# A change to a kernel

A Trainium2 kernel in Tile for eight cores. Each change is traced through the code before it is run; then its result is given, and at the end why.

## The inputs

From the reference program:

~~~python
kernel_name = 'mk_seq_preln_d1_jaxref_r4_aba6a8'
~~~

The reference program's inputs, by name, type and shape, before any split over the cores:

~~~text
L0_attn_x: bfloat16 [8, 1024, 256]
L0_attn_gamma: bfloat16 [256]
L0_attn_Wq: bfloat16 [256, 1024]
L0_attn_Wkv: bfloat16 [256, 2048]
L0_attn_W_bilinear: bfloat16 [16, 64, 64]
L0_attn_Wo: bfloat16 [1024, 256]
L0_ffn_ln1_g: bfloat16 [256]
L0_ffn_ln1_b: bfloat16 [256]
L0_ffn_w1: bfloat16 [1024, 256]
L0_ffn_b1: bfloat16 [1024]
L0_ffn_ln2_g: bfloat16 [1024]
L0_ffn_ln2_b: bfloat16 [1024]
L0_ffn_w2: bfloat16 [256, 1024]
L0_ffn_b2: bfloat16 [256]
~~~

## The kernel

This version passes the check below.

~~~python
import numpy as np
import concourse.bass as bass
import concourse.tile as tile
from concourse import mybir
FP32 = mybir.dt.float32
FP16 = mybir.dt.float16
BF16 = mybir.dt.bfloat16
ACT = mybir.ActivationFunctionType
ALU = mybir.AluOpType
AX = mybir.AxisListType
N = 1024
DIM = 256
NT = 8
NP = 8
EPS = 1e-5
def input_shard_spec():
    return {"L0_attn_x": (("core_a", "core_b", "hbm"), None, None)}
def _tables():
    d = 64
    theta = (1.0 / np.float32(10000.0) ** (np.arange(0, d, 2, dtype=np.float32) / np.float32(d))).astype(np.float32)
    fr = np.arange(N, dtype=np.float32)[:, None] * theta[None, :]
    emb = np.concatenate([fr, fr], axis=-1).astype(np.float32)
    c, s = np.cos(emb).T, np.sin(emb).T
    idx = np.arange(64)
    sgn = np.where(idx % 2 == 0, -1.0, 1.0)[:, None]
    cos2 = np.concatenate([c, c], 0)
    sin_signed = np.concatenate([s * sgn] * 2, 0)
    sin_partner = np.concatenate([s[idx ^ 1]] * 2, 0)
    tab = np.stack([cos2, sin_signed, sin_partner], 1).astype(np.float16)
    col = np.where(np.arange(128) % 2 == 0, 1.0, -1.0).astype(np.float32)[:, None]
    return tab, col
def kernel(tc, ins, outs):
    nc = tc.nc
    I = {k[3:]: v[tuple(slice(None) for _ in v.shape)] for k, v in ins.items()}
    out = outs[0]
    tab_np, sgn_np = _tables()
    tab_d = nc.inline_tensor(tab_np, name="rope_tab")
    sgn_d = nc.inline_tensor(sgn_np, name="row_sign")
    eye_d = nc.inline_tensor(np.eye(128, dtype=np.float16), name="eye16")
    from contextlib import ExitStack
    with ExitStack() as st:
        cp = st.enter_context(tc.sbuf_pool(name="const", bufs=1))
        wp = st.enter_context(tc.sbuf_pool(name="work", bufs=2))
        dp = st.enter_context(tc.tile_pool(name="dram", bufs=1, space=bass.MemoryType.DRAM))
        psS = st.enter_context(tc.psum_pool(name="psS", bufs=3))
        psM = st.enter_context(tc.psum_pool(name="psM", bufs=2))
        def mtile(shape, dt=FP32):
            return psM.tile(shape, dt, name="m", tag="m")
        x_sb = cp.tile([128, NT, DIM], BF16, name="x_sb")
        xv = I["attn_x"][0].rearrange("(t p) d -> p t d", p=128)
        nc.sync.dma_start(out=x_sb[:, 0:4], in_=xv[:, 0:4])
        nc.scalar.dma_start(out=x_sb[:, 4:8], in_=xv[:, 4:8])
        wq = cp.tile([128, 2, 1024], BF16, name="wq")
        wkv = cp.tile([128, 2, 2048], BF16, name="wkv")
        nc.sync.dma_start(out=wkv[:], in_=I["attn_Wkv"].rearrange("(c p) n -> p c n", p=128))
        nc.scalar.dma_start(out=wq[:], in_=I["attn_Wq"].rearrange("(c p) n -> p c n", p=128))
        ident = cp.tile([128, 128], FP16, name="ident")
        nc.gpsimd.dma_start(out=ident[:], in_=eye_d[:, :])
        vecs = cp.tile([128, 6, 2], BF16, name="vecs")
        nc.gpsimd.dma_start(out=vecs[:, 0, :], in_=I["attn_gamma"].rearrange("(c p) -> p c", p=128), allow_slow_non_contiguous=True)
        tab = cp.tile([128, 3, 1024], FP16, name="tab")
        nc.gpsimd.dma_start(out=tab[:], in_=tab_d[:, :, :])
        sgn = cp.tile([128, 1], FP32, name="sgn")
        nc.gpsimd.dma_start(out=sgn[:], in_=sgn_d[:, :])
        bd = cp.tile([128, NP, 128], BF16, name="bd")
        bdp = cp.tile([128, NP, 128], BF16, name="bdp")
        nc.gpsimd.memset(bd[:], 0.0)
        nc.gpsimd.memset(bdp[:], 0.0)
        W = I["attn_W_bilinear"]
        for par in range(2):
            o = 64 * par
            wv_ = W[par::2].rearrange("q d e -> d q e")
            nc.sync.dma_start(out=bd[o:o + 64, :, o:o + 64], in_=wv_)
            nc.sync.dma_start(out=bdp[o:o + 64:2, :, o:o + 64], in_=wv_[1::2])
            nc.sync.dma_start(out=bdp[o + 1:o + 64:2, :, o:o + 64], in_=wv_[0::2])
        wo = cp.tile([128, 8, DIM], BF16, name="wo")
        nc.sync.dma_start(out=wo[:], in_=I["attn_Wo"].rearrange("(c p) n -> p c n", p=128))
        nc.gpsimd.dma_start(out=vecs[:, 1, :], in_=I["ffn_ln1_g"].rearrange("(c p) -> p c", p=128), allow_slow_non_contiguous=True)
        nc.gpsimd.dma_start(out=vecs[:, 2, :], in_=I["ffn_ln1_b"].rearrange("(c p) -> p c", p=128), allow_slow_non_contiguous=True)
        hv = cp.tile([128, 3, 8], BF16, name="hv")
        nc.gpsimd.dma_start(out=hv[:, 0, :], in_=I["ffn_b1"].rearrange("(c p) -> p c", p=128), allow_slow_non_contiguous=True)
        nc.gpsimd.dma_start(out=hv[:, 1, :], in_=I["ffn_ln2_g"].rearrange("(c p) -> p c", p=128), allow_slow_non_contiguous=True)
        nc.gpsimd.dma_start(out=hv[:, 2, :], in_=I["ffn_ln2_b"].rearrange("(c p) -> p c", p=128), allow_slow_non_contiguous=True)
        b2bc = cp.tile([128, DIM], BF16, name="b2bc")
        nc.gpsimd.dma_start(out=b2bc[:], in_=I["ffn_b2"].partition_broadcast(128))
        vecf = cp.tile([128, 3, 2], FP32, name="vecf")
        st6 = cp.tile([128, NT, 6], FP32, name="st6")
        mv = cp.tile([128, NT, 2], FP32, name="mv")
        rr = cp.tile([128, NT, 3], FP32, name="rr")
        xnT = cp.tile([128, 2, N], FP16, name="xnT")
        gam = cp.tile([128, 2], FP32, name="gam")
        nc.vector.tensor_copy(out=gam[:], in_=vecs[:, 0, :])
        for t in range(NT):
            nc.vector.bn_stats(out=st6[:, t, :], in_=x_sb[:, t, :])
            nc.vector.bn_aggr(out=mv[:, t, :], in_=st6[:, t, :])
        mhalf = cp.tile([128, NT], FP32, name="mhalf")
        nc.gpsimd.memset(mhalf[:], -0.5)
        def double_rstd(var, r, tmp, n):
            nc.gpsimd.tensor_scalar(out=tmp, in0=var, scalar1=EPS, scalar2=None, op0=ALU.add)
            nc.gpsimd.tensor_tensor(out=tmp, in0=tmp, in1=mhalf[:, 0:n], op=ALU.pow)
            nc.gpsimd.tensor_tensor(out=r, in0=tmp, in1=tmp, op=ALU.mult)
            nc.gpsimd.tensor_tensor(out=r, in0=r, in1=var, op=ALU.mult)
            nc.gpsimd.tensor_scalar(out=r, in0=r, scalar1=EPS, scalar2=None, op0=ALU.add)
            nc.gpsimd.tensor_tensor(out=r, in0=r, in1=mhalf[:, 0:n], op=ALU.pow)
            nc.gpsimd.tensor_tensor(out=r, in0=r, in1=tmp, op=ALU.mult)
        double_rstd(mv[:, :, 1], rr[:, :, 0], rr[:, :, 1], NT)
        with tc.psum_pool(name="psT", bufs=1) if False else ExitStack():
            xh = cp.tile([128, NT, DIM], FP16, name="xh")
            for t in range(NT):
                nc.vector.tensor_scalar(out=xh[:, t, :], in0=x_sb[:, t, :], scalar1=mv[:, t, 0:1],
                                        scalar2=rr[:, t, 0:1], op0=ALU.subtract, op1=ALU.mult)
            for c in range(2):
                pt = mtile([128, N], FP16)
                for t in range(NT):
                    nc.tensor.transpose(out=pt[:, t * 128:(t + 1) * 128], in_=xh[:, t, c * 128:(c + 1) * 128], identity=ident[:])
                if c == 0:
                    nc.vector.tensor_scalar(out=xnT[:, c, :], in0=pt[:], scalar1=gam[:, c:c + 1], scalar2=None, op0=ALU.mult)
                else:
                    nc.scalar.activation(out=xnT[:, c, :], in_=pt[:], func=ACT.Copy, scale=gam[:, c:c + 1])
        for q in range(NP):
            pass
        nc.gpsimd.tensor_scalar(out=bdp[:], in0=bdp[:], scalar1=sgn[:, 0:1], scalar2=None, op0=ALU.mult)
        kt = cp.tile([128, NP, N], FP16, name="kt")
        va = cp.tile([128, NT, 16, 65], FP16, name="va")
        nc.gpsimd.memset(va[:, :, :, 64:65], 1.0)
        qz = [cp.tile([128, 2, 512], FP16, name=f"qz{p}") for p in range(NP)]
        for p in range(NP):
            nc.gpsimd.memset(qz[p][64:128, 0, :], 0.0)
            nc.gpsimd.memset(qz[p][0:64, 1, :], 0.0)
        def proj_kv(p):
            kraw = wp.tile([128, N], FP16, name="kraw")
            for j in range(2):
                ps = mtile([128, 512])
                for c in range(2):
                    nc.tensor.matmul(ps[:], wkv[:, c, p * 128:(p + 1) * 128], xnT[:, c, j * 512:(j + 1) * 512], start=c == 0, stop=c == 1)
                nc.scalar.copy(out=kraw[:, j * 512:(j + 1) * 512], in_=ps[:])
            kc = wp.tile([128, N], FP16, name="kc")
            ks = wp.tile([128, N], FP16, name="ks")
            nc.gpsimd.tensor_tensor(out=kc[:], in0=kraw[:], in1=tab[:, 0, :], op=ALU.mult)
            nc.vector.tensor_tensor(out=ks[:], in0=kraw[:], in1=tab[:, 2, :], op=ALU.mult)
            for j in range(2):
                ps = mtile([128, 512])
                nc.tensor.matmul(ps[:], bd[:, p, :], kc[:, j * 512:(j + 1) * 512], start=True, stop=False)
                nc.tensor.matmul(ps[:], bdp[:, p, :], ks[:, j * 512:(j + 1) * 512], start=False, stop=True)
                nc.scalar.mul(out=kt[:, p, j * 512:(j + 1) * 512], in_=ps[:], mul=0.125)
            for tb in range(2):
                ps = mtile([128, 4, 128])
                for i in range(4):
                    t = tb * 4 + i
                    for c in range(2):
                        nc.tensor.matmul(ps[:, i, :], xnT[:, c, t * 128:(t + 1) * 128],
                                         wkv[:, c, 1024 + p * 128:1024 + (p + 1) * 128], start=c == 0, stop=c == 1)
                nc.scalar.copy(out=va[:, tb * 4:(tb + 1) * 4, 2 * p:2 * p + 2, 0:64],
                               in_=ps[:].rearrange("p i (h d) -> p i h d", h=2))
        def proj_q(p, half):
            o = half * 512
            ps = mtile([128, 512])
            for c in range(2):
                nc.tensor.matmul(ps[:], wq[:, c, p * 128:(p + 1) * 128], xnT[:, c, o:o + 512], start=c == 0, stop=c == 1)
            qraw = wp.tile([128, 512], FP16, name="qraw")
            nc.scalar.copy(out=qraw[:], in_=ps[:])
            qsw = wp.tile([128, 512], FP16, name="qsw")
            nc.sync.dma_start(out=qsw[0:128:2, :], in_=qraw[1:128:2, :])
            nc.sync.dma_start(out=qsw[1:128:2, :], in_=qraw[0:128:2, :])
            qa = wp.tile([128, 512], FP16, name="qa")
            qb = wp.tile([128, 512], FP16, name="qb")
            nc.gpsimd.tensor_tensor(out=qa[:], in0=qraw[:], in1=tab[:, 0, o:o + 512], op=ALU.mult)
            nc.gpsimd.tensor_tensor(out=qb[:], in0=qsw[:], in1=tab[:, 1, o:o + 512], op=ALU.mult)
            for par in range(2):
                s = slice(64 * par, 64 * par + 64)
                nc.vector.tensor_tensor(out=qz[p][s, par, :], in0=qa[s, :], in1=qb[s, :], op=ALU.add)
        def unit(p, t, attn):
            P = wp.tile([128, 2, N], FP16, name="P", bufs=3)
            tl = t % 4
            for par in range(2):
                S = psS.tile([128, N], FP32, name="S", tag="S")
                for j in range(2):
                    nc.tensor.matmul(S[:, j * 512:(j + 1) * 512], qz[p][:, par, tl * 128:(tl + 1) * 128],
                                     kt[:, p, j * 512:(j + 1) * 512], start=True, stop=True)
                nm = wp.tile([128, 1], FP32, name="nm", bufs=6)
                nc.vector.tensor_reduce(out=nm[:], in_=S[:], axis=AX.X, op=ALU.max, negate=True)
                nc.scalar.activation(out=P[:, par, :], in_=S[:], func=ACT.Exp, bias=nm[:, 0:1])
            PT = wp.tile([128, 16, 128], FP16, name="PT", bufs=3)
            nc.sync.dma_start_transpose(out=PT[:], in_=P[:].rearrange("p a n -> p (a n)"))
            O = mtile([128, 2, 65])
            for par in range(2):
                for c in range(8):
                    nc.tensor.matmul(O[:, par, :], PT[:, par * 8 + c, :], va[:, c, 2 * p + par, :], start=c == 0, stop=c == 7)
            rc = wp.tile([128, 2, 1], FP32, name="rc", bufs=4)
            nc.vector.reciprocal(out=rc[:], in_=O[:, :, 64:65])
            nc.vector.tensor_tensor(out=attn[:, p * 128:(p + 1) * 128].rearrange("p (h d) -> p h d", h=2),
                                    in0=O[:, :, 0:64], in1=rc[:].to_broadcast([128, 2, 64]), op=ALU.mult)
        w1q = cp.tile([128, 2, 1024], BF16, name="w1q")
        gp = cp.tile([128, 8, 258], FP16, name="gp")
        b1f = cp.tile([128, 8], FP32, name="b1f")
        g1s = cp.tile([128, 2, 2], FP32, name="g1s")
        dbc = cp.tile([128, DIM], FP32, name="dbc")
        sc = cp.tile([128, 8], FP32, name="sc")
        ones_bf = cp.tile([128, 1], BF16, name="ones_bf")
        nc.gpsimd.memset(ones_bf[:], 1.0)
        def ffn_prep():
            with tc.sbuf_pool(name="prep", bufs=1) as pp:
                w1t = wp.tile([128, 2, 1024], BF16, name="g", tag="g", bufs=1)
                w2t = pp.tile([128, 8, DIM], BF16, name="w2t")
                nc.sync.dma_start_transpose(out=w1t[:], in_=I["ffn_w1"])
                nc.sync.dma_start_transpose(out=w2t[:], in_=I["ffn_w2"])
                ab = pp.tile([128, 2], FP32, name="ab")
                nc.vector.tensor_reduce(out=ab[:, 0:1], in_=w1t[:], axis=AX.XY, op=ALU.add, apply_absolute_value=True)
                nc.vector.tensor_reduce(out=ab[:, 1:2], in_=w2t[:], axis=AX.XY, op=ALU.add, apply_absolute_value=True)
                onesf = pp.tile([128, 128], FP32, name="onesf")
                nc.gpsimd.memset(onesf[:], 1.0)
                pm = mtile([128, 2])
                nc.tensor.matmul(pm[:], onesf[:], ab[:], start=True, stop=True)
                mn = pp.tile([128, 2], FP32, name="mn")
                nc.vector.tensor_scalar(out=mn[:], in0=pm[:], scalar1=1.0 / (1024 * 256), scalar2=EPS, op0=ALU.mult, op1=ALU.max)
                nc.vector.reciprocal(out=sc[:, 0:2], in_=mn[:])
                nc.vector.reciprocal(out=sc[:, 2:4], in_=sc[:, 0:2])
                neg = wp.tile([128, 8 * DIM], BF16, name="gq", tag="gq", bufs=1)
                w2q = pp.tile([128, 8, DIM], BF16, name="w2q")
                for src, dst, k in ((w1t[:].rearrange("p a b -> p (a b)"), w1q[:].rearrange("p a b -> p (a b)"), 0),
                                    (w2t[:].rearrange("p a b -> p (a b)"), w2q[:].rearrange("p a b -> p (a b)"), 1)):
                    nc.vector.tensor_scalar(out=neg[:], in0=src, scalar1=sc[:, k:k + 1], scalar2=-0.5, op0=ALU.mult, op1=ALU.is_lt)
                    nc.vector.tensor_scalar(out=dst, in0=src, scalar1=sc[:, k:k + 1], scalar2=0.5, op0=ALU.mult, op1=ALU.is_gt)
                    nc.vector.tensor_tensor(out=dst, in0=dst, in1=neg[:], op=ALU.subtract)
                nc.gpsimd.tensor_copy(out=b1f[:], in_=hv[:, 0, :])
                nc.gpsimd.tensor_scalar(out=g1s[:, 0, :], in0=vecs[:, 1, :], scalar1=sc[:, 2:3], scalar2=None, op0=ALU.mult)
                nc.gpsimd.tensor_scalar(out=g1s[:, 1, :], in0=vecs[:, 2, :], scalar1=sc[:, 2:3], scalar2=None, op0=ALU.mult)
                g2 = pp.tile([128, 8, DIM], FP16, name="g2m")
                g2f = pp.tile([128, 8, 1], FP32, name="g2f")
                nc.gpsimd.tensor_copy(out=g2f[:, :, 0], in_=hv[:, 1, :])
                for c in range(8):
                    nc.vector.tensor_scalar(out=g2[:, c, :], in0=w2q[:, c, :], scalar1=g2f[:, c, :], scalar2=None, op0=ALU.mult)
                ones16 = pp.tile([128, 128], FP16, name="ones16")
                nc.gpsimd.memset(ones16[:], 1.0 / 1024)
                pc = mtile([128, DIM])
                for c in range(8):
                    nc.tensor.matmul(pc[:], ones16[:], g2[:, c, :], start=c == 0, stop=c == 7)
                csum = pp.tile([128, DIM], FP32, name="csum")
                nc.vector.tensor_copy(out=csum[:], in_=pc[:])
                for c in range(8):
                    nc.vector.tensor_tensor(out=gp[:, c, 0:DIM], in0=g2[:, c, :], in1=csum[:], op=ALU.subtract)
                nc.gpsimd.memset(gp[:, :, DIM:DIM + 2], 1.0)
                bb = pp.tile([128, 8, 128], BF16, name="bb")
                nc.gpsimd.tensor_copy(out=bb[:], in_=hv[:, 2, :].unsqueeze(2).to_broadcast([128, 8, 128]))
                pd = mtile([128, DIM])
                for c in range(8):
                    nc.tensor.matmul(pd[:], bb[:, c, :], w2q[:, c, :], start=c == 0, stop=c == 7)
                nc.vector.scalar_tensor_tensor(out=dbc[:], in0=pd[:], scalar=sc[:, 3:4], in1=b2bc[:], op0=ALU.mult, op1=ALU.add)
        every_d = dp.tile([8, 128, NT, DIM], BF16, name="every")
        obuf = cp.tile([128, NT, DIM], BF16, name="obuf")
        x1d = {}
        hT = {}
        def post_attn(t, attn, hslot, hTt):
            aT = wp.tile([128, 8, 128], FP16, name="aT")
            nc.sync.dma_start_transpose(out=aT[:], in_=attn[:])
            py = mtile([128, DIM])
            for c in range(8):
                nc.tensor.matmul(py[:], aT[:, c, :], wo[:, c, :], start=c == 0, stop=c == 7)
            x1 = wp.tile([128, DIM], FP32, name="x1")
            nc.vector.tensor_tensor(out=x1[:], in0=py[:], in1=x_sb[:, t, :], op=ALU.add)
            s6 = wp.tile([128, 6], FP32, name="s6")
            m2 = wp.tile([128, 2], FP32, name="m2")
            r2 = wp.tile([128, 2], FP32, name="r2")
            nc.vector.bn_stats(out=s6[:], in_=x1[:])
            nc.vector.bn_aggr(out=m2[:], in_=s6[:])
            double_rstd(m2[:, 1:2], r2[:, 0:1], r2[:, 1:2], 1)
            xd = wp.tile([128, DIM], FP32, name="xd", bufs=5)
            nc.gpsimd.tensor_tensor(out=xd[:], in0=x1[:], in1=dbc[:], op=ALU.add)
            x1d[t] = xd
            xh1 = wp.tile([128, DIM], FP16, name="xh1")
            nc.vector.tensor_scalar(out=xh1[:], in0=x1[:], scalar1=m2[:, 0:1], scalar2=r2[:, 0:1], op0=ALU.subtract, op1=ALU.mult)
            pt = mtile([128, 2, 128], FP16)
            for c in range(2):
                nc.tensor.transpose(out=pt[:, c, :], in_=xh1[:, c * 128:(c + 1) * 128], identity=ident[:])
            for c in range(2):
                nc.vector.tensor_scalar(out=hTt[:, c, hslot * 128:(hslot + 1) * 128], in0=pt[:, c, :], scalar1=g1s[:, 0, c:c + 1],
                                        scalar2=g1s[:, 1, c:c + 1], op0=ALU.mult, op1=ALU.add)
        def ffn(tiles, hTt):
            n = 128 * len(tiles)
            g = wp.tile([128, 8, 512], FP16, name="g", tag="g", bufs=1)
            gq = wp.tile([128, 8, 512], BF16, name="gq", tag="gq", bufs=1)
            for hc in range(8):
                ph = mtile([128, 512])
                for c in range(2):
                    nc.tensor.matmul(ph[:, 0:n], w1q[:, c, hc * 128:(hc + 1) * 128], hTt[:, c, 0:n], start=c == 0, stop=c == 1)
                nc.scalar.activation(out=g[:, hc, 0:n], in_=ph[:, 0:n], func=ACT.Gelu, bias=b1f[:, hc:hc + 1])
                nc.gpsimd.tensor_tensor(out=gq[:, hc, 0:n], in0=g[:, hc, 0:n], in1=g[:, hc, 0:n], op=ALU.mult)
            for i, t in enumerate(tiles):
                s = slice(i * 128, (i + 1) * 128)
                po = mtile([128, 258])
                for hc in range(8):
                    nc.tensor.matmul(po[:, 0:257], g[:, hc, s], gp[:, hc, 0:257], start=hc == 0, stop=hc == 7)
                for hc in range(8):
                    nc.tensor.matmul(po[:, 257:258], gq[:, hc, s], ones_bf[:], start=hc == 0, stop=hc == 7)
                q = wp.tile([128, 4], FP32, name="q4")
                nc.vector.tensor_scalar(out=q[:, 0:2], in0=po[:, 256:258], scalar1=1.0 / 1024, scalar2=None, op0=ALU.mult)
                nc.gpsimd.tensor_tensor(out=q[:, 2:3], in0=q[:, 0:1], in1=q[:, 0:1], op=ALU.mult)
                nc.gpsimd.tensor_tensor(out=q[:, 1:2], in0=q[:, 1:2], in1=q[:, 2:3], op=ALU.subtract)
                nc.gpsimd.tensor_scalar(out=q[:, 1:2], in0=q[:, 1:2], scalar1=EPS, scalar2=None, op0=ALU.add)
                nc.gpsimd.tensor_tensor(out=q[:, 1:2], in0=q[:, 1:2], in1=mhalf[:, 0:1], op=ALU.pow)
                nc.gpsimd.tensor_tensor(out=q[:, 3:4], in0=q[:, 1:2], in1=sc[:, 3:4], op=ALU.mult)
                nc.vector.scalar_tensor_tensor(out=obuf[:, t, :], in0=po[:, 0:DIM], scalar=q[:, 3:4], in1=x1d[t][:], op0=ALU.mult, op1=ALU.add)
        attnA = [cp.tile([128, 1024], FP16, name=f"attnA{t}") for t in range(4)]
        for p in range(NP):
            proj_q(p, 0)
            proj_kv(p)
            for t in range(4):
                unit(p, t, attnA[t])
            if p == 2:
                ffn_prep()
        hA = cp.tile([128, 2, 512], FP16, name="hA")
        hB = cp.tile([128, 2, 512], FP16, name="hB")
        for p in range(NP):
            proj_q(p, 1)
        for t in range(4, 8):
            attnB = wp.tile([128, 1024], FP16, name="attnB")
            for p in range(NP):
                unit(p, t, attnB)
            if t == 4:
                for u in range(4):
                    post_attn(u, attnA[u], u, hA)
            if t == 5:
                ffn([0, 1, 2, 3], hA)
            post_attn(t, attnB, t - 4, hB)
        ffn([4, 5, 6, 7], hB)
        groups = [list(range(8))]
        snd = dp.tile([128, NT, DIM], BF16, name="snd")
        with tc.collective(replica_groups=groups, shared_outs=[every_d[:]], sems=1) as cc:
            (recv,) = cc.sems
            inc = cc.remote_dma_broadcast_einops(every_d[:].rearrange("r p t d -> r p (t d)"), obuf[:].rearrange("p t d -> p (t d)"), remote_sem=recv, repeat="R p f -> S R p f")
            cc.wait_inc(recv, inc, acquire=[every_d[:]])
        ov = out.rearrange("b (t p) d -> b p t d", p=128)
        engs = [nc.sync, nc.scalar, nc.sync, nc.scalar, nc.sync, nc.scalar, nc.sync, nc.scalar]
        for r in range(8):
            engs[r].dma_start(out=ov[r], in_=every_d[r])
~~~

## The check

Each version is built for the chip and then run in the instruction-level simulator with its race detector on. The run must end, and the outputs must be finite and agree with the reference within bounds. A version can fail by a data race, a semaphore race, a deadlock, NaN or inf, wrong values, a read of memory that it has not written, or a refusal by the build. The simulator fills memory that was never written with NaN and refuses most reads of bytes that still belong to an earlier tile. Tile gives a tile its slot at its first write; tiles of one tag take their slots in the order in which the code first writes them, while other ready work may be reordered; a deadlock over slots is found when the kernel is built.

## Change 1, to the kernel above

~~~diff
--- before.py
+++ after.py
@@ -26,7 +26,8 @@
     cos2 = np.concatenate([c, c], 0)
     sin_signed = np.concatenate([s * sgn] * 2, 0)
     sin_partner = np.concatenate([s[idx ^ 1]] * 2, 0)
-    tab = np.stack([cos2, sin_signed, sin_partner], 1).astype(np.float16)
+    perm = (np.arange(128)[None, :] * 8 + np.arange(8)[:, None]).reshape(-1)
+    tab = np.stack([cos2, sin_signed, sin_partner], 1)[:, :, perm].astype(np.float16)
     col = np.where(np.arange(128) % 2 == 0, 1.0, -1.0).astype(np.float32)[:, None]
     return tab, col
 def kernel(tc, ins, outs):
@@ -47,7 +48,7 @@
         def mtile(shape, dt=FP32):
             return psM.tile(shape, dt, name="m", tag="m")
         x_sb = cp.tile([128, NT, DIM], BF16, name="x_sb")
-        xv = I["attn_x"][0].rearrange("(t p) d -> p t d", p=128)
+        xv = I["attn_x"][0].rearrange("(p t) d -> p t d", p=128)
         nc.sync.dma_start(out=x_sb[:, 0:4], in_=xv[:, 0:4])
         nc.scalar.dma_start(out=x_sb[:, 4:8], in_=xv[:, 4:8])
         wq = cp.tile([128, 2, 1024], BF16, name="wq")
@@ -127,31 +128,40 @@
         for p in range(NP):
             nc.gpsimd.memset(qz[p][64:128, 0, :], 0.0)
             nc.gpsimd.memset(qz[p][0:64, 1, :], 0.0)
-        def proj_kv(p):
-            kraw = wp.tile([128, N], FP16, name="kraw")
-            for j in range(2):
-                ps = mtile([128, 512])
-                for c in range(2):
-                    nc.tensor.matmul(ps[:], wkv[:, c, p * 128:(p + 1) * 128], xnT[:, c, j * 512:(j + 1) * 512], start=c == 0, stop=c == 1)
-                nc.scalar.copy(out=kraw[:, j * 512:(j + 1) * 512], in_=ps[:])
+        raws = {}
+        def proj_k(p, j):
+            if j == 0:
+                raws[p] = wp.tile([128, N], FP16, name="kraw")
+            kraw = raws[p]
+            ps = mtile([128, 512])
+            for c in range(2):
+                nc.tensor.matmul(ps[:], wkv[:, c, p * 128:(p + 1) * 128], xnT[:, c, j * 512:(j + 1) * 512], start=c == 0, stop=c == 1)
+            nc.scalar.copy(out=kraw[:, j * 512:(j + 1) * 512], in_=ps[:])
+        kcs = {}
+        def rope_k(p):
+            kraw = raws[p]
             kc = wp.tile([128, N], FP16, name="kc")
             ks = wp.tile([128, N], FP16, name="ks")
+            kcs[p] = (kc, ks)
+            e2 = nc.vector if p == 0 else nc.gpsimd
             nc.gpsimd.tensor_tensor(out=kc[:], in0=kraw[:], in1=tab[:, 0, :], op=ALU.mult)
-            nc.vector.tensor_tensor(out=ks[:], in0=kraw[:], in1=tab[:, 2, :], op=ALU.mult)
-            for j in range(2):
-                ps = mtile([128, 512])
-                nc.tensor.matmul(ps[:], bd[:, p, :], kc[:, j * 512:(j + 1) * 512], start=True, stop=False)
-                nc.tensor.matmul(ps[:], bdp[:, p, :], ks[:, j * 512:(j + 1) * 512], start=False, stop=True)
-                nc.scalar.mul(out=kt[:, p, j * 512:(j + 1) * 512], in_=ps[:], mul=0.125)
-            for tb in range(2):
-                ps = mtile([128, 4, 128])
-                for i in range(4):
-                    t = tb * 4 + i
-                    for c in range(2):
-                        nc.tensor.matmul(ps[:, i, :], xnT[:, c, t * 128:(t + 1) * 128],
-                                         wkv[:, c, 1024 + p * 128:1024 + (p + 1) * 128], start=c == 0, stop=c == 1)
-                nc.scalar.copy(out=va[:, tb * 4:(tb + 1) * 4, 2 * p:2 * p + 2, 0:64],
-                               in_=ps[:].rearrange("p i (h d) -> p i h d", h=2))
+            e2.tensor_tensor(out=ks[:], in0=kraw[:], in1=tab[:, 2, :], op=ALU.mult)
+        def bil_k(p, j):
+            kc, ks = kcs[p]
+            ps = mtile([128, 512])
+            nc.tensor.matmul(ps[:], bd[:, p, :], kc[:, j * 512:(j + 1) * 512], start=True, stop=False)
+            nc.tensor.matmul(ps[:], bdp[:, p, :], ks[:, j * 512:(j + 1) * 512], start=False, stop=True)
+            nc.scalar.mul(out=kt[:, p, j * 512:(j + 1) * 512], in_=ps[:], mul=0.125)
+        def proj_v(p, tb):
+            ps = mtile([128, 4, 128])
+            for i in range(4):
+                t = tb * 4 + i
+                for c in range(2):
+                    nc.tensor.matmul(ps[:, i, :], xnT[:, c, t * 128:(t + 1) * 128],
+                                     wkv[:, c, 1024 + p * 128:1024 + (p + 1) * 128], start=c == 0, stop=c == 1)
+            nc.scalar.copy(out=va[:, tb * 4:(tb + 1) * 4, 2 * p:2 * p + 2, 0:64],
+                           in_=ps[:].rearrange("p i (h d) -> p i h d", h=2))
+        qrs = {}
         def proj_q(p, half):
             o = half * 512
             ps = mtile([128, 512])
@@ -160,28 +170,37 @@
             qraw = wp.tile([128, 512], FP16, name="qraw")
             nc.scalar.copy(out=qraw[:], in_=ps[:])
             qsw = wp.tile([128, 512], FP16, name="qsw")
-            nc.sync.dma_start(out=qsw[0:128:2, :], in_=qraw[1:128:2, :])
-            nc.sync.dma_start(out=qsw[1:128:2, :], in_=qraw[0:128:2, :])
+            nc.gpsimd.dma_start(out=qsw[0:128:2, :], in_=qraw[1:128:2, :])
+            nc.gpsimd.dma_start(out=qsw[1:128:2, :], in_=qraw[0:128:2, :])
             qa = wp.tile([128, 512], FP16, name="qa")
             qb = wp.tile([128, 512], FP16, name="qb")
             nc.gpsimd.tensor_tensor(out=qa[:], in0=qraw[:], in1=tab[:, 0, o:o + 512], op=ALU.mult)
             nc.gpsimd.tensor_tensor(out=qb[:], in0=qsw[:], in1=tab[:, 1, o:o + 512], op=ALU.mult)
+            qrs[p, half] = (qa, qb)
+        def rope_q(p, half):
+            qa, qb = qrs[p, half]
             for par in range(2):
                 s = slice(64 * par, 64 * par + 64)
                 nc.vector.tensor_tensor(out=qz[p][s, par, :], in0=qa[s, :], in1=qb[s, :], op=ALU.add)
-        def unit(p, t, attn):
-            P = wp.tile([128, 2, N], FP16, name="P", bufs=3)
+        Pt = {}
+        def unit_a(p, t, par):
+            if par == 0:
+                Pt[p, t] = wp.tile([128, 2, N], FP16, name="P", bufs=4)
+            P = Pt[p, t]
             tl = t % 4
-            for par in range(2):
-                S = psS.tile([128, N], FP32, name="S", tag="S")
-                for j in range(2):
-                    nc.tensor.matmul(S[:, j * 512:(j + 1) * 512], qz[p][:, par, tl * 128:(tl + 1) * 128],
-                                     kt[:, p, j * 512:(j + 1) * 512], start=True, stop=True)
-                nm = wp.tile([128, 1], FP32, name="nm", bufs=6)
-                nc.vector.tensor_reduce(out=nm[:], in_=S[:], axis=AX.X, op=ALU.max, negate=True)
-                nc.scalar.activation(out=P[:, par, :], in_=S[:], func=ACT.Exp, bias=nm[:, 0:1])
-            PT = wp.tile([128, 16, 128], FP16, name="PT", bufs=3)
-            nc.sync.dma_start_transpose(out=PT[:], in_=P[:].rearrange("p a n -> p (a n)"))
+            S = psS.tile([128, N], FP32, name="S", tag="S")
+            for j in range(2):
+                nc.tensor.matmul(S[:, j * 512:(j + 1) * 512], qz[p][:, par, tl * 128:(tl + 1) * 128],
+                                 kt[:, p, j * 512:(j + 1) * 512], start=True, stop=True)
+            nm = wp.tile([128, 1], FP32, name="nm", bufs=6)
+            nc.vector.tensor_reduce(out=nm[:], in_=S[:], axis=AX.X, op=ALU.max, negate=True)
+            nc.scalar.activation(out=P[:, par, :], in_=S[:], func=ACT.Exp, bias=nm[:, 0:1])
+            if par == 1:
+                PT = wp.tile([128, 16, 128], FP16, name="PT", tag="PT", bufs=4)
+                nc.sync.dma_start_transpose(out=PT[:], in_=P[:].rearrange("p a n -> p (a n)"))
+                Pt[p, t] = PT
+        def unit_b(p, t, attn):
+            PT = Pt.pop((p, t))
             O = mtile([128, 2, 65])
             for par in range(2):
                 for c in range(8):
@@ -201,7 +220,7 @@
         def ffn_prep():
             with tc.sbuf_pool(name="prep", bufs=1) as pp:
                 w1t = wp.tile([128, 2, 1024], BF16, name="g", tag="g", bufs=1)
-                w2t = pp.tile([128, 8, DIM], BF16, name="w2t")
+                w2t = wp.tile([128, 8, DIM], BF16, name="w2t", tag="PT", bufs=4)
                 nc.sync.dma_start_transpose(out=w1t[:], in_=I["ffn_w1"])
                 nc.sync.dma_start_transpose(out=w2t[:], in_=I["ffn_w2"])
                 ab = pp.tile([128, 2], FP32, name="ab")
@@ -216,7 +235,7 @@
                 nc.vector.reciprocal(out=sc[:, 0:2], in_=mn[:])
                 nc.vector.reciprocal(out=sc[:, 2:4], in_=sc[:, 0:2])
                 neg = wp.tile([128, 8 * DIM], BF16, name="gq", tag="gq", bufs=1)
-                w2q = pp.tile([128, 8, DIM], BF16, name="w2q")
+                w2q = wp.tile([128, 8, DIM], BF16, name="w2q", tag="PT", bufs=4)
                 for src, dst, k in ((w1t[:].rearrange("p a b -> p (a b)"), w1q[:].rearrange("p a b -> p (a b)"), 0),
                                     (w2t[:].rearrange("p a b -> p (a b)"), w2q[:].rearrange("p a b -> p (a b)"), 1)):
                     nc.vector.tensor_scalar(out=neg[:], in0=src, scalar1=sc[:, k:k + 1], scalar2=-0.5, op0=ALU.mult, op1=ALU.is_lt)
@@ -225,7 +244,7 @@
                 nc.gpsimd.tensor_copy(out=b1f[:], in_=hv[:, 0, :])
                 nc.gpsimd.tensor_scalar(out=g1s[:, 0, :], in0=vecs[:, 1, :], scalar1=sc[:, 2:3], scalar2=None, op0=ALU.mult)
                 nc.gpsimd.tensor_scalar(out=g1s[:, 1, :], in0=vecs[:, 2, :], scalar1=sc[:, 2:3], scalar2=None, op0=ALU.mult)
-                g2 = pp.tile([128, 8, DIM], FP16, name="g2m")
+                g2 = wp.tile([128, 8, DIM], FP16, name="g2m", tag="PT", bufs=4)
                 g2f = pp.tile([128, 8, 1], FP32, name="g2f")
                 nc.gpsimd.tensor_copy(out=g2f[:, :, 0], in_=hv[:, 1, :])
                 for c in range(8):
@@ -275,61 +294,91 @@
             for c in range(2):
                 nc.vector.tensor_scalar(out=hTt[:, c, hslot * 128:(hslot + 1) * 128], in0=pt[:, c, :], scalar1=g1s[:, 0, c:c + 1],
                                         scalar2=g1s[:, 1, c:c + 1], op0=ALU.mult, op1=ALU.add)
-        def ffn(tiles, hTt):
-            n = 128 * len(tiles)
-            g = wp.tile([128, 8, 512], FP16, name="g", tag="g", bufs=1)
-            gq = wp.tile([128, 8, 512], BF16, name="gq", tag="gq", bufs=1)
+        gts = {}
+        def ffn1(key, hc, hTt, n):
+            if hc == 0:
+                gts[key] = wp.tile([128, 8, 512], FP16, name="g", tag="g", bufs=1), wp.tile([128, 8, 512], BF16, name="gq", tag="gq", bufs=1)
+            g, gq = gts[key]
+            ph = mtile([128, 512])
+            for c in range(2):
+                nc.tensor.matmul(ph[:, 0:n], w1q[:, c, hc * 128:(hc + 1) * 128], hTt[:, c, 0:n], start=c == 0, stop=c == 1)
+            nc.scalar.activation(out=g[:, hc, 0:n], in_=ph[:, 0:n], func=ACT.Gelu, bias=b1f[:, hc:hc + 1])
+            nc.gpsimd.tensor_tensor(out=gq[:, hc, 0:n], in0=g[:, hc, 0:n], in1=g[:, hc, 0:n], op=ALU.mult)
+        def ffn2(key, i, t):
+            g, gq = gts[key]
+            s = slice(i * 128, (i + 1) * 128)
+            po = mtile([128, 258])
             for hc in range(8):
-                ph = mtile([128, 512])
-                for c in range(2):
-                    nc.tensor.matmul(ph[:, 0:n], w1q[:, c, hc * 128:(hc + 1) * 128], hTt[:, c, 0:n], start=c == 0, stop=c == 1)
-                nc.scalar.activation(out=g[:, hc, 0:n], in_=ph[:, 0:n], func=ACT.Gelu, bias=b1f[:, hc:hc + 1])
-                nc.gpsimd.tensor_tensor(out=gq[:, hc, 0:n], in0=g[:, hc, 0:n], in1=g[:, hc, 0:n], op=ALU.mult)
-            for i, t in enumerate(tiles):
-                s = slice(i * 128, (i + 1) * 128)
-                po = mtile([128, 258])
-                for hc in range(8):
-                    nc.tensor.matmul(po[:, 0:257], g[:, hc, s], gp[:, hc, 0:257], start=hc == 0, stop=hc == 7)
-                for hc in range(8):
-                    nc.tensor.matmul(po[:, 257:258], gq[:, hc, s], ones_bf[:], start=hc == 0, stop=hc == 7)
-                q = wp.tile([128, 4], FP32, name="q4")
-                nc.vector.tensor_scalar(out=q[:, 0:2], in0=po[:, 256:258], scalar1=1.0 / 1024, scalar2=None, op0=ALU.mult)
-                nc.gpsimd.tensor_tensor(out=q[:, 2:3], in0=q[:, 0:1], in1=q[:, 0:1], op=ALU.mult)
-                nc.gpsimd.tensor_tensor(out=q[:, 1:2], in0=q[:, 1:2], in1=q[:, 2:3], op=ALU.subtract)
-                nc.gpsimd.tensor_scalar(out=q[:, 1:2], in0=q[:, 1:2], scalar1=EPS, scalar2=None, op0=ALU.add)
-                nc.gpsimd.tensor_tensor(out=q[:, 1:2], in0=q[:, 1:2], in1=mhalf[:, 0:1], op=ALU.pow)
-                nc.gpsimd.tensor_tensor(out=q[:, 3:4], in0=q[:, 1:2], in1=sc[:, 3:4], op=ALU.mult)
-                nc.vector.scalar_tensor_tensor(out=obuf[:, t, :], in0=po[:, 0:DIM], scalar=q[:, 3:4], in1=x1d[t][:], op0=ALU.mult, op1=ALU.add)
-        attnA = [cp.tile([128, 1024], FP16, name=f"attnA{t}") for t in range(4)]
-        for p in range(NP):
-            proj_q(p, 0)
-            proj_kv(p)
-            for t in range(4):
-                unit(p, t, attnA[t])
-            if p == 2:
-                ffn_prep()
+                nc.tensor.matmul(po[:, 0:257], g[:, hc, s], gp[:, hc, 0:257], start=hc == 0, stop=hc == 7)
+            for hc in range(8):
+                nc.tensor.matmul(po[:, 257:258], gq[:, hc, s], ones_bf[:], start=hc == 0, stop=hc == 7)
+            q = wp.tile([128, 4], FP32, name="q4")
+            nc.vector.tensor_scalar(out=q[:, 0:2], in0=po[:, 256:258], scalar1=1.0 / 1024, scalar2=None, op0=ALU.mult)
+            nc.gpsimd.tensor_tensor(out=q[:, 2:3], in0=q[:, 0:1], in1=q[:, 0:1], op=ALU.mult)
+            nc.gpsimd.tensor_tensor(out=q[:, 1:2], in0=q[:, 1:2], in1=q[:, 2:3], op=ALU.subtract)
+            nc.gpsimd.tensor_scalar(out=q[:, 1:2], in0=q[:, 1:2], scalar1=EPS, scalar2=None, op0=ALU.add)
+            nc.gpsimd.tensor_tensor(out=q[:, 1:2], in0=q[:, 1:2], in1=mhalf[:, 0:1], op=ALU.pow)
+            nc.gpsimd.tensor_tensor(out=q[:, 3:4], in0=q[:, 1:2], in1=sc[:, 3:4], op=ALU.mult)
+            nc.vector.scalar_tensor_tensor(out=obuf[:, t, :], in0=po[:, 0:DIM], scalar=q[:, 3:4], in1=x1d[t][:], op0=ALU.mult, op1=ALU.add)
+        attn = {t: cp.tile([128, 1024], FP16, name=f"attn{t}") for t in range(6)}
+        attn[6], attn[7] = attn[0], attn[1]
         hA = cp.tile([128, 2, 512], FP16, name="hA")
         hB = cp.tile([128, 2, 512], FP16, name="hB")
+        from functools import partial as F
+        units = [(p, t) for p in range(NP) for t in range(4)] + [(p, t) for t in range(4, 8) for p in range(NP)]
+        fill = {u: [] for u in range(64 + 8)}
         for p in range(NP):
-            proj_q(p, 1)
-        for t in range(4, 8):
-            attnB = wp.tile([128, 1024], FP16, name="attnB")
-            for p in range(NP):
-                unit(p, t, attnB)
-            if t == 4:
-                for u in range(4):
-                    post_attn(u, attnA[u], u, hA)
-            if t == 5:
-                ffn([0, 1, 2, 3], hA)
-            post_attn(t, attnB, t - 4, hB)
-        ffn([4, 5, 6, 7], hB)
+            b = 4 * (p - 1)
+            if p > 0:
+                fill[b] += [F(proj_k, p, 0), F(proj_k, p, 1), F(rope_k, p)]
+                fill[b + 1] += [F(proj_q, p, 0)]
+                fill[b + 1] += [F(proj_v, p, 0)]
+                fill[b + 2] += [F(bil_k, p, 0), F(rope_q, p, 0), F(bil_k, p, 1)]
+                fill[b + 3] += [F(proj_v, p, 1)]
+            fill[b + 9] += [F(proj_q, p, 1)]
+            fill[b + 11] += [F(rope_q, p, 1)]
+        for i in range(4):
+            fill[36 + i] += [F(post_attn, i, attn[i], i, hA)]
+        for hc in range(8):
+            fill[42 + hc // 4] += [F(ffn1, 0, hc, hA, 512)]
+        for i in range(4):
+            fill[45 + i] += [F(ffn2, 0, i, i)]
+        fill[45] += [F(post_attn, 4, attn[4], 0, hB)]
+        fill[53] += [F(post_attn, 5, attn[5], 1, hB)]
+        fill[61] += [F(post_attn, 6, attn[6], 2, hB)]
+        proj_k(0, 0)
+        proj_k(0, 1)
+        rope_k(0)
+        proj_q(0, 0)
+        bil_k(0, 0)
+        bil_k(0, 1)
+        rope_q(0, 0)
+        proj_v(0, 0)
+        proj_v(0, 1)
+        ffn_prep()
+        LAG = 3
+        for u in range(64 + LAG):
+            if u < 64:
+                p, t = units[u]
+                unit_a(p, t, 0)
+                unit_a(p, t, 1)
+            for f in fill[u]:
+                f()
+            if u >= LAG:
+                p, t = units[u - LAG]
+                unit_b(p, t, attn[t])
+        post_attn(7, attn[7], 3, hB)
+        for hc in range(8):
+            ffn1(1, hc, hB, 512)
+        for i in range(4):
+            ffn2(1, i, 4 + i)
         groups = [list(range(8))]
         snd = dp.tile([128, NT, DIM], BF16, name="snd")
         with tc.collective(replica_groups=groups, shared_outs=[every_d[:]], sems=1) as cc:
             (recv,) = cc.sems
             inc = cc.remote_dma_broadcast_einops(every_d[:].rearrange("r p t d -> r p (t d)"), obuf[:].rearrange("p t d -> p (t d)"), remote_sem=recv, repeat="R p f -> S R p f")
             cc.wait_inc(recv, inc, acquire=[every_d[:]])
-        ov = out.rearrange("b (t p) d -> b p t d", p=128)
+        ov = out.rearrange("b (p t) d -> b p t d", p=128)
         engs = [nc.sync, nc.scalar, nc.sync, nc.scalar, nc.sync, nc.scalar, nc.sync, nc.scalar]
         for r in range(8):
             engs[r].dma_start(out=ov[r], in_=every_d[r])
~~~

### Trace

1. Hunks in order.
- `_tables`: the last axis of `tab` is permuted by `perm`.
- `xv`: `(t p)` becomes `(p t)`.
- `proj_kv` splits into `proj_k`, `rope_k`, `bil_k`, `proj_v`; `ks` goes to GpSimd for p > 0. Tags kraw, kc, ks, m.
- `proj_q` splits off `rope_q`; the `qsw` DMAs move to GpSimd. Tags qraw, qsw, qa, qb.
- `unit` becomes `unit_a`/`unit_b`; P and PT go to 4 bufs.
- `w2t`, `w2q`, `g2` move from `prep` to tag PT.
- `ffn` becomes `ffn1`/`ffn2`.
- The driver becomes a 67-trip loop with a `fill` table and LAG 3; `attn[6]`, `attn[7]` alias `attn[0]`, `attn[1]`.
- `ov`: `(p t)`.

2. Token order. `xv` now puts token 8p+t at partition p, slot t, so `xnT` column t*128+p is token 8p+t. `perm` has shape (8,128) with entry 8p+t at row t, flattened to t*128+p. Column 130 (t=1, p=2) is token 17, and perm[130] = 2*8+1 = 17. K columns and V rows share this order, so the softmax sum pairs them. The residual `x_sb[:, t, :]` and `obuf[:, t, :]` keep (p,t), and `ov` writes token 8p+t. All four agree.

3. Could fancy indexing leave `tab_np` non-contiguous and upset `inline_tensor`? `np.cos(emb).T` is already Fortran-ordered and `np.concatenate`/`np.stack` tend to keep that order, so a non-C layout was probably already accepted in the first version. The logical values are right; how the builder serialises the array is not printed.

4. Fill indices, by hand. p=0: b=-4, so only fill[5] and fill[7] are used. p=1: fill[0] K, fill[1] Q and V, fill[2] `bil_k`/`rope_q`, fill[3] V; half 1 at fill[9], fill[11]. p=7: b=24, fill[24..27], then fill[33], fill[35]. No negative key and none above 61, while `fill` covers 0..71.

5. Are `kt` and `qz` written before `unit_a` reads them? Pair p is first read at u=4p. `kt[:, p]` and `qz[p]` come at fill[4p-2]; for p=1 that is 2 before 4. Pair 0 is built before the loop. `va` for p ends at fill[4p-1], and `unit_b(p,0)` runs at u=4p+3. Closed.

6. Half 1 overwrites `qz[p]` at fill[4p+7]; the last half-0 reader is `unit_a(p,3)` at 4p+3, earlier in code, so the tracked WAR points the right way. The first half-1 reader is u=32+p; for p=7 that is 39 against fill[35], for p=0 32 against 7. The zero halves written by the memsets are untouched by `qz[p][s, par, :]`.

7. Does holding `qa`, `qb` across fills overfill two slots? Allocation sequence: (0,0) before the loop, (1,0) at u=1, then at u=5 (0,1) followed by (2,0). Slot 0 is free after `rope_q(0,0)`, slot 1 after `rope_q(1,0)` at u=2. At u=6 and u=7 both new pairs are consumed; at u=9 (1,1) and (3,0) follow. Never more than two live, and each reuse has its old readers earlier in code. kraw, kc, ks: pair p-2 has finished before pair p starts.

8. PT tag, four slots. `ffn_prep` writes w2t, w2q, g2 in order, each 8*256*2 = 4096 bytes, as PT is 16*128*2 = 4096. PT for u=0 takes the fourth; u=1 takes w2t's, whose reads all lie in `ffn_prep`, and u=2, u=3 take w2q's and g2's likewise. At u=4 the slot of PT 0 is needed; `unit_b(0,0)` ran in trip 3. In a middle trip u=20, live are 20, 19, 18, 17 until `unit_b` of 17 at the end of the trip: exactly four. At u=63, likewise 63..60; trips 64..66 drain. No allocation precedes its release in code, so no slot cycle.

9. P: `Pt[p, t]` holds P at par 0, is looked up at par 1, then is replaced by PT; `unit_b` pops PT. P for u reuses u-4, whose transpose is traced earlier. S, nm and every m tile are consumed inside one function, so psS (3 x 2 banks) plus psM (2) still make 8 banks.

10. `attn` readiness. `unit_b(7,i)` runs at u=31+i; `post_attn(i)` at 36+i. Tile 4: last `unit_b` at 42, read at fill[45]. Tile 5: 50 before 53. Tile 6: 58 before 61. Tile 7: 66, read after the loop. Alias: `attn[6]` is first written at u=51, after `post_attn(0)` at 36; `attn[7]` at u=59, after 37. The same tile object carries the dependency.

11. FFN. `hA` complete at 39, `ffn1` at 42 and 43, `ffn2` at 45..48. The second g, gq are allocated after the loop; w1t and neg, earlier users of these single slots, end in `ffn_prep`. xd has 5 slots: 0..3 at 36..39, xd 4 at 45, xd 5 at 53 replacing xd 0, read by `ffn2` at 45. xd 6 and 7 replace 1 and 2, read at 46 and 47. `ffn2(1, i, 4+i)` reads x1d[4..7], all live. `hB` slots 0..3 come at 45, 53, 61 and after the loop.

12. `ffn_prep` now precedes all units. `hv`, `vecs`, `b2bc`, `mhalf`, `ident` are written above its call; `w1q`, `gp`, `dbc`, `sc` precede `post_attn`. The three psM tiles there are evacuated in sequence.

13. Operand legality. GpSimd `ks` reads `kraw` and `tab`, both SBUF; the Trainium skill's PSUM page bars GpSimd only from PSUM. The `qsw` DMAs on GpSimd neither transpose nor cast; the skill's DMA page ties only transposes to HWDGE. Their odd and even partition writes are disjoint, and `qb` reads both through tracked dependencies. Transposes stay on the sync queue, so no second transposing stream appears.

14. PSUM accumulation. In `proj_v` and O each group of one bank finishes before the next starts, and `po` columns 0:257 finish before 257:258. The skill's rule that `first_mm` clears the bits of the whole bank then harms nothing, since finished groups are only read.

15. Space: P +4096, PT +4096, prep -12288; the six attn tiles keep 12288 bytes. Net -4096 if all pools coexist. Should prep space be shared with later tiles, the full sum matters: const about 119.5 thousand bytes, work 81,920, prep about 4 thousand, some 205.4 thousand against about 212,800. It fits.

16. Weighing. No fault followed from any step. The riskiest new access is the PT slot reuse at exactly four live tiles, closed by `unit_b` in the same trip as `u - LAG` with LAG 3. Remaining doubt lies in builder behaviour over shared tags. The forecast is a pass.

Verdict before the run: it passes the check (chance of passing: 89 in 100).

### Result

The version passed the check.

## Why change 1 passed

A near version deadlocked:

~~~text
concourse.bass_interp.DeadlockException: Deadlock detected!
Tile w2t_541 (needed by I-543, InstDmaTransposeAnt from kernel.py::225) is waiting for a slot of tag 'PT' of pool 'work' (bufs=4); all of that tag's slots are held by PT_383, PT_408, PT_453, PT_501.
If the tiles on a line above must be live at the same time, raise bufs= for their tag or give some of them another tag.
Core 0, ins I-546, InstTensorReduce from kernel.py::228 deadlocked waiting for instruction I-543, InstDmaTransposeAnt from kernel.py::225 to complete in instruction I-546
[cut]
~~~

From that version to this one:

~~~diff
--- before.py
+++ after.py
@@ -338,5 +338,4 @@
             fill[b + 9] += [F(proj_q, p, 1)]
             fill[b + 11] += [F(rope_q, p, 1)]
-        fill[5] += [ffn_prep]
         for i in range(4):
             fill[36 + i] += [F(post_attn, i, attn[i], i, hA)]
@@ -357,4 +356,5 @@
         proj_v(0, 0)
         proj_v(0, 1)
+        ffn_prep()
         LAG = 3
         for u in range(64 + LAG):
~~~

The riskiest place is the PT tag, which has four slots and now also serves `w2t`, `w2q` and `g2`. In the loop, `unit_a` takes a PT slot on trip u. The oldest PT is released only by `unit_b` at the end of trip u, because `LAG = 3`, so from trip 3 to trip 63 all four slots are held between those two calls.

In the passing version `ffn_prep()` stands before the loop. Its three tiles take free slots, and all their reads are traced inside `ffn_prep`, so the PT tiles that follow can reuse those slots.

The near version ran `ffn_prep` from `fill[5]`, between `unit_a` and `unit_b` of trip 5. At that point the PTs of units 2, 3, 4 and 5 were live; unit 1 had been consumed on trip 4. `w2t` was a fifth tile. The message says exactly this: `w2t_541` waits for a slot of tag 'PT' with bufs=4, all held by four PT tiles. Those holders are units 2 to 5, since the tag gives its slots in code order and `w2t` comes after the PT of unit 5. The first of them is freed only by the matmuls of `unit_b` for unit 2, written later than `ffn_prep`. Those matmuls cannot be moved ahead of `ffn_prep`: they write `O`, a tile of tag m, and tiles of one tag are first written in code order, so `O` comes after `pm`. The matmul into `pm` reads `ab`, which is reduced from `w2t`, and that closes the cycle. The full tag comes from the message, and the order within a tag from the stated Tile behaviour.

On a chip. No chip run of this version is shown, and a pass in the simulator leaves that open.

The trace in hindsight. Step 8 decided it: it counted four live PT tiles in a middle trip and placed the `ffn_prep` tiles ahead of the loop, which is the real risk and the line that closes it.

The figure of step 7 stands: "Never more than two live" holds for qa and qb at trips 5, 9, 13, 17, 21 and 25, the trips that allocate two pairs.

One figure is slightly low: the 81,920 bytes for `work` in step 15 leave out its small tiles (nm, rc, s6, m2, r2, q4), which add less than 600 bytes, so the sum still fits. 

Step 3 rested on unprinted behaviour of `inline_tensor`, and step 15 left open whether the `prep` space is shared; the pass settles that the table values and the space are accepted. Step 16's doubt "builder behaviour over shared tags" is settled by the pass for this order.

To carry over. When short-lived tiles are moved onto the tag of a software-pipelined tile, count the live tiles of that tag at the exact call point, between the newest allocation and the lagged release, and not only per trip.
